# A change to a kernel

A Trainium2 kernel in Tile for eight cores. Each change is traced through the code before it is run; then its result is given, and at the end why.

## The inputs

From the reference program:

~~~python
kernel_name = 'mk_flamingo_gated_d1_seqx_r4_c88f54'
~~~

The reference program's inputs, by name, type and shape, before any split over the cores:

~~~text
x: bfloat16 [32, 112, 256]
ctx_1024: bfloat16 [32, 375, 256]
g_xattn: bfloat16 [1]
g_ffn: bfloat16 [1]
L0_xattn_Wq: bfloat16 [256, 256]
L0_xattn_bq: bfloat16 [256]
L0_xattn_Wk: bfloat16 [256, 256]
L0_xattn_bk: bfloat16 [256]
L0_xattn_Wv: bfloat16 [256, 256]
L0_xattn_bv: bfloat16 [256]
L0_xattn_Wo: bfloat16 [256, 256]
L0_xattn_bo: bfloat16 [256]
L0_xattn_w1: bfloat16 [64, 3]
L0_xattn_b1: bfloat16 [64]
L0_xattn_w2: bfloat16 [64, 64]
L0_xattn_b2: bfloat16 [64]
L0_xattn_w3: bfloat16 [1, 64]
L0_xattn_b3: bfloat16 [1]
L0_ffn_w_gate: bfloat16 [1024, 256]
L0_ffn_w_up: bfloat16 [1024, 256]
L0_ffn_w_down: bfloat16 [256, 1024]
~~~

## The kernel

This version passes the check below.

~~~python
import math
from contextlib import ExitStack
from concourse import mybir
from concourse.kernels.custom_comms.mesh import tile_mesh_allgather_device
AF = mybir.ActivationFunctionType
OP = mybir.AluOpType
AX = mybir.AxisListType
ET = mybir.EngineType
F32 = mybir.dt.float32
F16 = mybir.dt.float16
BF = mybir.dt.bfloat16
CORES = ("core_a", "core_b", "hbm")
GROUPS = [list(range(8))]
B, S, K, D, H, DK, G = 4, 112, 375, 256, 16, 16, 4
KP = 125
MAGIC = 1536.0
LOG_T_MIN, LOG_T_MAX = math.log(0.1), math.log(10.0)
LAG = 8
def input_shard_spec():
    return {
        "x": (CORES, None, None),
        "ctx_1024": (CORES, None, None),
        "L0_ffn_w_gate": (CORES, None),
        "L0_ffn_w_up": (CORES, None),
        "L0_ffn_w_down": (None, CORES),
    }
def kernel(tc, ins, outs):
    nc = tc.nc
    act = nc.scalar.activation
    ve, pe, gp = nc.vector, nc.tensor, nc.gpsimd
    out = outs[0]
    x_d, ctx_d = ins["x"], ins["ctx_1024"]
    with ExitStack() as es:
        cst = es.enter_context(tc.sbuf_pool(name="cst", bufs=1))
        rot = es.enter_context(tc.sbuf_pool(name="rot", bufs=2))
        sml = es.enter_context(tc.sbuf_pool(name="sml", bufs=4))
        psS = es.enter_context(tc.psum_pool(name="psS", bufs=1))
        psT = es.enter_context(tc.psum_pool(name="psT", bufs=3))
        psM = es.enter_context(tc.psum_pool(name="psM", bufs=3))
        es.enter_context(tc.manual_schedule(engines={ET.PE, ET.DVE, ET.Activation, ET.Pool}))
        def pm(shape=(128, 512), dt=F32):
            return psM.tile(list(shape), dt, name="pm", tag="pm")
        xs = cst.tile([S, B, D], BF, name="xs")
        cx = cst.tile([128, B, 3, D], BF, name="cx")
        w_sb = {n: cst.tile([128, 2, D], BF, name="w" + n) for n in ("Wq", "Wk", "Wv", "Wo")}
        def ldw(eng, n):
            eng.dma_start(out=w_sb[n][:], in_=ins["L0_xattn_" + n][:, :].rearrange("(a p) d -> p a d", p=128))
        def ldc(b):
            nc.sync.dma_start(out=cx[0:KP, b], in_=ctx_d[b, :, :].rearrange("(p t) d -> p t d", t=3))
        R_OFF = {}
        off = 0
        for n, sz in (("bq", 256), ("bk", 256), ("bv", 256), ("bo", 256), ("w1", 192), ("w3", 64),
                      ("b1", 64), ("b2", 64), ("b3", 1), ("gx", 1), ("gf", 1)):
            R_OFF[n] = (off, sz)
            off += sz
        rows = cst.tile([1, off + 1], BF, name="rows")
        def rw(n, a=0, e=None):
            o, sz = R_OFF[n]
            return rows[0:1, o + a:o + (sz if e is None else e)]
        warm = cst.tile([1, 2], F32, name="warm")
        ldc(0)
        ldw(nc.scalar, "Wk")
        for n in ("bk", "bq"):
            nc.scalar.dma_start(out=rw(n), in_=ins["L0_xattn_" + n][:].rearrange("(o f) -> o f", o=1))
        nc.sync.dma_start(out=xs[:, 0], in_=x_d[0, :, :])
        ldw(nc.sync, "Wq")
        ve.memset(warm[:], 0.0)
        act(warm[:, 0:1], warm[:, 1:2], AF.Exp)
        nc.sync.dma_start(out=xs[:, 1:B], in_=x_d[1:B, :, :].rearrange("b t d -> t b d"))
        ldc(1)
        ldw(nc.sync, "Wv")
        for n in ("bv", "bo", "b1", "b2", "b3"):
            nc.sync.dma_start(out=rw(n), in_=ins["L0_xattn_" + n][:].rearrange("(o f) -> o f", o=1))
        nc.sync.dma_start(out=rw("w1"), in_=ins["L0_xattn_w1"][:, :].flatten().rearrange("(o f) -> o f", o=1))
        nc.sync.dma_start(out=rw("w3"), in_=ins["L0_xattn_w3"][:, :])
        nc.sync.dma_start(out=rw("gx"), in_=ins["g_xattn"][:].rearrange("(o f) -> o f", o=1))
        nc.sync.dma_start(out=rw("gf"), in_=ins["g_ffn"][:].rearrange("(o f) -> o f", o=1))
        w2s = cst.tile([64, 64], BF, name="w2s")
        nc.sync.dma_start(out=w2s[:], in_=ins["L0_xattn_w2"][:, :])
        ldw(nc.sync, "Wo")
        fw = cst.tile([128, 3, D], BF, name="fw")
        nc.sync.dma_start(out=fw[:, 0, :], in_=ins["L0_ffn_w_gate"][:, :])
        nc.sync.dma_start(out=fw[:, 1, :], in_=ins["L0_ffn_w_up"][:, :])
        nc.sync.dma_start(out=fw[:, 2, :].rearrange("p (a f) -> p a f", a=2),
                          in_=ins["L0_ffn_w_down"][:, :].rearrange("(a p) f -> p a f", p=128))
        ldc(2)
        ldc(3)
        idn = cst.tile([128, 128], BF, name="idn")
        gp.memset(idn[:], 0.0)
        gp.affine_select(out=idn[:], in_=idn[:], compare_op=OP.not_equal, fill=1.0, base=0,
                         pattern=[[-1, 128]], channel_multiplier=1)
        wqT = cst.tile([128, 2, G, 4, 32], BF, name="wqT")
        wkT = cst.tile([128, 2, G, 4, 32], BF, name="wkT")
        ve.memset(wkT[:].rearrange("p a g j r -> p (a g j r)").bitcast(F32), 0.0)
        ve.memset(wqT[:].rearrange("p a g j r -> p (a g j r)").bitcast(F32), 0.0)
        mhalf = cst.tile([128, 4], F32, name="mhalf")
        gp.memset(mhalf[:], -0.5)
        pbq = cst.tile([1, 2, G, 4, 32], BF, name="pbq")
        ve.memset(pbq[:], 0.0)
        ve.memset(pbq[:, 1, :, :, 0:1], 1.0)
        ones_r = cst.tile([1, 128], BF, name="ones_r")
        ve.memset(ones_r[:], 1.0)
        ones_k = cst.tile([128, 1], BF, name="ones_k")
        ve.memset(ones_k[:], 1.0)
        idx = cst.tile([128, 113], BF, name="idx")
        gp.tensor_copy(idx[0:S, 0:S], idn[0:S, 0:S])
        gp.memset(idx[0:S, S:S + 1], 1.0)
        hm = cst.tile([128, 4], F32, name="hm")
        gp.memset(hm[:], 1.0 / K)
        gp.affine_select(out=hm[:], in_=hm[:], compare_op=OP.is_ge, fill=0.0, base=0,
                         pattern=[[-32, 4]], channel_multiplier=1)
        gp.affine_select(out=hm[:], in_=hm[:], compare_op=OP.is_ge, fill=0.0, base=31,
                         pattern=[[32, 4]], channel_multiplier=-1)
        QT = cst.tile([128, B, G, 128], BF, name="QT")
        KT_ = cst.tile([128, B, G, 384], BF, name="KT")
        Mx = cst.tile([S, B, G, 4, 32], BF, name="Mx")
        V = cst.tile([128, B, 3, H, 17], BF, name="V")
        gp.memset(QT[:, :, :, S + 1:128], 0.0)
        gp.memset(KT_[:, :, :, K:384], 0.0)
        xn = cst.tile([S, B, D], BF, name="xn")
        st = cst.tile([S, B, 6], F32, name="st")
        mv = cst.tile([S, B, 2], F32, name="mv")
        rs = cst.tile([S, B], F32, name="rs")
        def ln1(b):
            ve.bn_stats(st[:, b, :], xs[:, b, :])
            ve.bn_aggr(mv[:, b, :], st[:, b, :])
        def ln1r(b):
            gp.tensor_scalar(rs[:, b:b + 1], mv[:, b, 1:2], 1e-5, None, OP.add)
            gp.tensor_tensor(rs[:, b:b + 1], rs[:, b:b + 1], mhalf[0:S, 0:1], OP.pow)
        def ln1n(b):
            ve.tensor_scalar(xn[:, b, :], xs[:, b, :], mv[:, b, 0:1], rs[:, b:b + 1], OP.subtract, OP.mult)
        wvT = cst.tile([128, 2, D], BF, name="wvT")
        woT = cst.tile([128, 2, D], BF, name="woT")
        wT = {"Wq": wqT, "Wk": wkT, "Wv": wvT, "Wo": woT}
        def w_tr(n):
            p = pm((128, 2, 256), BF)
            for kt in range(2):
                for ob in range(2):
                    pe.transpose(p[:, kt, ob * 128:ob * 128 + 128], w_sb[n][:, ob, kt * 128:kt * 128 + 128], idn[:])
            return p
        def pad_view(w):
            return w[:].rearrange("p a g j r -> p a (g j) r")[:, :, :, 1:17]
        cTs = [cst.tile([128, 2, K], BF, name=f"cT{i}") for i in range(2)]
        def c_tr(b):
            p = pm((128, 2, 3, 126), BF)
            for a in range(2):
                for t in range(3):
                    pe.transpose(p[:, a, t, 0:KP], cx[0:KP, b, t, a * 128:a * 128 + 128], idn[0:KP, 0:KP])
            return p
        ksum = cst.tile([128, B, G], F32, name="ksum")
        qsum = cst.tile([128, B, G], F32, name="qsum")
        a0 = cst.tile([128, B, G, 4], BF, name="a0")
        cb = cst.tile([128, 24], F32, name="cb")
        xT_ = [cst.tile([128, 2, 113], BF, name=f"xT{i}") for i in range(2)]
        def x_tr(b):
            p = pm((128, 2, 113))
            for a in range(2):
                pe.matmul(p[:, a, :], lhsT=xn[:, b, a * 128:a * 128 + 128], rhs=idx[0:S, :], start=True, stop=True)
            return p
        def k_proj(b, g):
            pk = pm((128, K))
            cT = cTs[b % 2]
            for a in range(2):
                pe.matmul(pk[:], lhsT=wkT[:, a, g].rearrange("p j r -> p (j r)"), rhs=cT[:, a, :],
                          start=(a == 0), stop=(a == 1))
            act(KT_[:, b, g, 0:K], pk[:], AF.Identity, bias=cb[:, 4 + g:5 + g], accum_out=ksum[:, b, g:g + 1])
        def q_proj(b):
            pq = pm((128, G, 113))
            for g in range(G):
                for a in range(2):
                    pe.matmul(pq[:, g, :], lhsT=wqT[:, a, g].rearrange("p j r -> p (j r)"), rhs=xT_[b % 2][:, a, :],
                              start=(a == 0), stop=(a == 1))
            ve.tensor_tensor(QT[:, b, :, 0:113], pq[:], cb[:, 0:4].unsqueeze(2).to_broadcast([128, G, 113]), OP.add)
        def v_proj(b, t):
            pv = pm((128, 256))
            for a in range(2):
                pe.matmul(pv[0:KP, :], lhsT=cTs[b % 2][:, a, t * KP:t * KP + KP], rhs=wvT[:, a, :], start=(a == 0), stop=(a == 1))
            act(V[0:KP, b, t, :, 1:17], pv[0:KP, :].rearrange("p (h d) -> p h d", d=16), AF.Copy)
        def means(b):
            gp.tensor_tensor(qsum[:, b, :], QT[:, b, :, S], cb[:, 16:20], OP.add)
            gp.tensor_tensor(qsum[:, b, :], qsum[:, b, :], ksum[:, b, :], OP.mult)
            gp.tensor_tensor(a0[:, b], qsum[:, b, :].unsqueeze(2).to_broadcast([128, G, 4]),
                             hm[:].unsqueeze(1).to_broadcast([128, G, 4]), OP.mult)
        def project(b):
            ln1(b)
            ln1r(b)
            yield
            p = c_tr(b)
            ve.tensor_copy(cTs[b % 2][:].rearrange("p a (t k) -> p a t k", t=3), p[:, :, :, 0:KP])
            yield
            ln1n(b)
            yield
            yield
            k_proj(b, 0)
            yield
            p = x_tr(b)
            act(xT_[b % 2][:], p[:], AF.Copy)
            yield
            k_proj(b, 1)
            yield
            q_proj(b)
            yield
            k_proj(b, 2)
            yield
            k_proj(b, 3)
            yield
            for t in range(3):
                v_proj(b, t)
                yield
            means(b)
            xcb(b)
        ln1(0)
        p = w_tr("Wk")
        act(pad_view(wkT), p[:].rearrange("p a (h d) -> p a h d", d=16), AF.Copy)
        ln1r(0)
        p = c_tr(0)
        ve.tensor_copy(cTs[0][:].rearrange("p a (t k) -> p a t k", t=3), p[:, :, :, 0:KP])
        for i, n in enumerate(("bq", "bk")):
            gp.tensor_copy(pbq[:, i].rearrange("o g j r -> o (g j) r")[:, :, 1:17],
                           rw(n).rearrange("o (h d) -> o h d", d=16))
        p = w_tr("Wq")
        ve.tensor_copy(pad_view(wqT), p[:].rearrange("p a (h d) -> p a h d", d=16))
        ln1n(0)
        pb = pm((128, 16))
        for i in range(2):
            for g in range(G):
                pe.matmul(pb[:, i * 4 + g:i * 4 + g + 1], lhsT=pbq[0:1, i, g].rearrange("o j r -> o (j r)"),
                          rhs=ones_r[0:1, 0:1], start=True, stop=True)
        ve.tensor_copy(cb[:, 0:8], pb[:, 0:8])
        ve.tensor_scalar(cb[:, 16:20], cb[:, 0:4], float(S - 1), None, OP.mult)
        k_proj(0, 0)
        p = x_tr(0)
        ve.tensor_copy(xT_[0][:], p[:])
        k_proj(0, 1)
        q_proj(0)
        gp.memset(Mx[:].rearrange("p b g j r -> p (b g j r)").bitcast(F32), 0.0)
        gp.memset(V[:, :, :, :, 0], 1.0)
        E1 = [cst.tile([128, 4, 3, 128], BF, name=f"e1_{i}") for i in range(3)]
        E2 = [cst.tile([128, 4, 3, 128], BF, name=f"e2_{i}") for i in range(2)]
        EA = [cst.tile([128, 4, 3, 128], BF, name=f"ea_{i}") for i in range(3)]
        for t in E1 + E2 + EA:
            gp.memset(t[:, :, :, S:128], 0.0)
        idh = cst.tile([128, 128], F16, name="idh")
        gp.tensor_copy(idh[:], idn[:])
        ones_f = cst.tile([128, 128], F32, name="ones_f")
        gp.memset(ones_f[:], 1.0)
        mag = cst.tile([128, 2], F32, name="mag")
        gp.memset(mag[:, 0:1], MAGIC)
        mone = cst.tile([64, 16], F32, name="mone")
        gp.memset(mone[:], -1.0)
        gp.memset(mag[:, 1:2], -MAGIC)
        xc = cst.tile([S, B, D], F32, name="xc")
        cv = cst.tile([S, 256], F32, name="cv")
        tg = cst.tile([128, 2], F32, name="tg")
        w1b = cst.tile([128, 3, 64], BF, name="w1b")
        w3b = cst.tile([64, 128], BF, name="w3b")
        w2T = cst.tile([64, 64], BF, name="w2T")
        bvb = cst.tile([128, 2, S], BF, name="bvb")
        def xcb(b):
            gp.tensor_tensor(xc[:, b, :], xs[:, b, :], cv[:], OP.add)
        def rest_of_setup():
            k_proj(0, 2)
            yield
            k_proj(0, 3)
            yield
            p = w_tr("Wv")
            act(wvT[:], p[:], AF.Copy)
            yield
            for t in range(3):
                v_proj(0, t)
                yield
            p = w_tr("Wo")
            act(woT[:], p[:], AF.Copy)
            yield
            pb = pm((128, 512))
            for a in range(2):
                pe.matmul(pb[:, a:1 + a], lhsT=rw("bv", a * 128, a * 128 + 128), rhs=ones_r[0:1, 0:1], start=True, stop=True)
            pe.matmul(pb[0:64, 2:3], lhsT=rw("b1"), rhs=ones_r[0:1, 0:1], start=True, stop=True)
            pe.matmul(pb[0:64, 3:4], lhsT=rw("b2"), rhs=ones_r[0:1, 0:1], start=True, stop=True)
            w1r = rw("w1").rearrange("o (d f) -> o f d", f=3)
            pe.matmul(pb[0:64, 4:5], lhsT=w1r[:, 2, :], rhs=ones_r[0:1, 0:1], start=True, stop=True)
            o0 = R_OFF["b3"][0]
            pe.matmul(pb[:, 5:8], lhsT=ones_r[0:1, :], rhs=rows[0:1, o0:o0 + 3], start=True, stop=True)
            pe.matmul(pb[:, 16:208], lhsT=ones_r[0:1, :], rhs=rw("w1"), start=True, stop=True)
            pe.matmul(pb[0:64, 208:336], lhsT=rw("w3"), rhs=ones_r[0:1, :], start=True, stop=True)
            ve.tensor_copy(cb[:, 8:10], pb[:, 0:2])
            ve.tensor_copy(cb[0:64, 10:13], pb[0:64, 2:5])
            ve.tensor_copy(cb[:, 13:16], pb[:, 5:8])
            pw1 = pb[:, 16:208].rearrange("p (d f) -> p f d", f=3)
            ve.tensor_copy(w1b[:, 0, :], pw1[:, 0, :])
            ve.tensor_scalar(w1b[:, 1, :], pw1[:, 1, :], -1.0, None, OP.mult)
            ve.tensor_scalar(w1b[:, 2, :], pw1[:, 2, :], 4.0 / (K - 1), None, OP.mult)
            ve.tensor_copy(w3b[:], pb[0:64, 208:336])
            yield
            p2 = pm((64, 64), BF)
            pe.transpose(p2[:], w2s[:], idn[0:64, 0:64])
            ve.tensor_copy(w2T[:], p2[:])
            gp.tensor_scalar(cb[0:64, 20:21], cb[0:64, 12:13], -1.0 / (K * (K - 1)), None, OP.mult)
            gp.tensor_tensor(cb[0:64, 20:21], cb[0:64, 20:21], cb[0:64, 10:11], OP.add)
            gp.tensor_scalar(cb[0:64, 20:21], cb[0:64, 20:21], 4.0 * S, None, OP.mult)
            act(tg[:], cb[:, 14:16], AF.Tanh)
            ve.tensor_copy(bvb[:], cb[:, 8:10].unsqueeze(2).to_broadcast([128, 2, S]))
            yield
            pc = pm((S, 256))
            for a in range(2):
                pe.matmul(pc[:], lhsT=bvb[:, a, :], rhs=woT[:, a, :], start=(a == 0), stop=False)
            pe.matmul(pc[:], lhsT=ones_r[0:1, 0:S], rhs=rw("bo"), start=False, stop=True)
            ve.tensor_scalar(cv[:], pc[:], tg[0:S, 0:1], None, OP.mult)
            yield
            means(0)
            xcb(0)
        asum = cst.tile([128, 4], F32, name="asum")
        allsum = cst.tile([128, 8, 4], F32, name="allsum")
        tsum = cst.tile([128, 4], F32, name="tsum")
        wa = cst.tile([128, 4], F32, name="wa")
        wth = cst.tile([128, 2, 4], F32, name="wth")
        wq3 = cst.tile([128, 768], BF, name="wq3")
        wn3 = cst.tile([128, 3, 256], BF, name="wn3")
        wt3 = cst.tile([128, 3, 256], BF, name="wt3")
        wall = cst.tile([128, 8, 768], BF, name="wall")
        def ffn_weights():
            ve.memset(asum[:, 3:4], 0.0)
            ve.tensor_reduce(asum[:, 0:3], fw[:], AX.X, OP.add, apply_absolute_value=True)
            yield
            tile_mesh_allgather_device(tc, allsum[:], asum[:], "R p f -> S p R f", replica_groups=GROUPS)
            for _ in range(12):
                yield
            ve.tensor_reduce(tsum[:], allsum[:].rearrange("p r f -> p f r"), AX.X, OP.add)
            pt = pm((128, 4))
            pe.matmul(pt[:], lhsT=ones_f[:], rhs=tsum[:], start=True, stop=True)
            yield
            ve.tensor_scalar(wa[:], pt[:], 1.0 / 262144.0, 1e-5, OP.mult, OP.max)
            ve.tensor_scalar(wth[:, 0, :], wa[:], 0.5, None, OP.mult)
            ve.tensor_scalar(wth[:, 1, :], wa[:], -0.5, None, OP.mult)
            yield
            for k in range(3):
                ve.tensor_scalar(wn3[:, k], fw[:, k], wth[:, 1, k:k + 1], None, OP.is_lt)
                ve.scalar_tensor_tensor(wt3[:, k], fw[:, k], wth[:, 0, k:k + 1], wn3[:, k], OP.is_gt, OP.subtract)
                yield
            pw = pm((128, 768), BF)
            for k in range(3):
                for a in range(2):
                    pe.transpose(pw[:, k * 256 + a * 128:k * 256 + a * 128 + 128], wt3[:, k, a * 128:a * 128 + 128], idn[:])
            act(wq3[:], pw[:], AF.Copy)
            yield
            tile_mesh_allgather_device(tc, wall[:], wq3[:], "R p f -> S p R f", replica_groups=GROUPS)
        QA = cst.tile([128, B, G, S], BF, name="QA")
        Q2 = cst.tile([128, B, G, S], BF, name="Q2")
        vstat = cst.tile([S, B, H], BF, name="vstat")
        def s_half(u, half):
            b, g = divmod(u, G)
            ps = psS.tile([128, 2, 512], F32, name="s", tag="s")
            for jj in range(2):
                j = 2 * half + jj
                pe.matmul(ps[:, jj, 0:K], lhsT=QT[32 * j:32 * j + 32, b, g, :], rhs=KT_[32 * j:32 * j + 32, b, g, 0:K],
                          start=True, stop=True)
            ve.tensor_reduce(Mx[:, b, g, 2 * half:2 * half + 2, 0], ps[0:S, :, 0:K], AX.X, OP.max, negate=True)
        def m_tr(u):
            b, g = divmod(u, G)
            p = pm((128, S))
            pe.matmul(p[:], lhsT=Mx[:, b, g].rearrange("p j r -> p (j r)"), rhs=idn[0:S, 0:S], start=True, stop=True)
            ve.tensor_tensor(QA[:, b, g, :], p[:], QT[:, b, g, 0:S], OP.add)
        def t_all(src, u, dst, scale):
            b, g = divmod(u, G)
            for j in range(4):
                p = psT.tile([128, 3, S], F32, name="t", tag="t")
                for t in range(3):
                    pe.matmul(p[:, t, :], lhsT=KT_[32 * j:32 * j + 32, b, g, t * KP:t * KP + 128],
                              rhs=src[32 * j:32 * j + 32, b, g, :], start=True, stop=True)
                act(dst[:, j, :, 0:S], p[:], AF.Exp, scale=scale)
        def square(u, half):
            e1, e2 = E1[u % 3], E2[u % 2]
            eng = gp if half == 0 else ve
            sl = slice(2 * half, 2 * half + 2)
            eng.tensor_tensor(e2[:, sl, :, 0:S], e1[:, sl, :, 0:S], e1[:, sl, :, 0:S], OP.mult)
        def sums_av(u, v):
            p = pm((128, 4, 20))
            if u is not None:
                bu, gu = divmod(u, G)
                for i, e in enumerate((E1[u % 3], E2[u % 2])):
                    for j in range(4):
                        for t in range(3):
                            c = 18 * i
                            pe.matmul(p[:, j, c:c + 1], lhsT=e[0:KP, j, t, :], rhs=ones_k[0:KP], start=(t == 0), stop=(t == 2))
            if v is not None:
                bv, gv = divmod(v, G)
                ea = EA[v % 3]
                for j in range(4):
                    for t in range(3):
                        pe.matmul(p[:, j, 1:18], lhsT=ea[0:KP, j, t, :], rhs=V[0:KP, bv, t, 4 * gv + j, :], start=(t == 0), stop=(t == 2))
            r = sml.tile([S, 4, 2], F32, name="sr")
            lo, hi = (0 if u is not None else 1), (2 if v is not None else 1)
            ve.reciprocal(r[:, :, lo:hi], p[0:S, :, lo:hi])
            return p, r
        def sums_av_post(u, v, p, r):
            if u is not None:
                bu, gu = divmod(u, G)
                r2 = sml.tile([S, 4], F32, name="sr2")
                ve.tensor_tensor(r2[:], p[0:S, :, 18], r[:, :, 0], OP.mult)
                gp.tensor_tensor(vstat[:, bu, 4 * gu:4 * gu + 4], r2[:], r[:, :, 0], OP.mult)
            if v is not None:
                bv, gv = divmod(v, G)
                ve.tensor_tensor(ob_[bv % 2][:, 64 * gv:64 * gv + 64].rearrange("p (j d) -> p j d", d=16), p[0:S, :, 2:18],
                                 r[:, :, 1].unsqueeze(2).to_broadcast([S, 4, 16]), OP.mult)
        AS = [0.254829592, -0.284496736, 1.421413741, -1.453152027, 1.061405429]
        def gelu(p, bias, sc, o):
            t_ = lambda n: sml.tile([64, 16], F32, name=n)
            z, ax, tt, e, sq, acc, m = (t_(n) for n in ("gz", "gax", "gtt", "ge", "gsq", "gacc", "gm"))
            if sc == 1.0:
                ve.tensor_scalar(z[:], p[:], 1.0 / (4.0 * S), bias, OP.mult, OP.add)
            else:
                ve.tensor_scalar(z[:], p[:], bias, None, OP.add)
            yield
            ve.scalar_tensor_tensor(ax[:], z[:], -1.0, z[:], OP.mult, OP.max)
            yield
            ve.tensor_scalar(tt[:], ax[:], 0.3275911 / math.sqrt(2.0) / sc, 1.0, OP.mult, OP.add)
            ve.tensor_tensor(sq[:], ax[:], ax[:], OP.mult)
            act(e[:], sq[:], AF.Exp, scale=-0.5 / (sc * sc))
            yield
            ve.reciprocal(tt[:], tt[:])
            ve.tensor_scalar(acc[:], tt[:], AS[4], None, OP.mult)
            yield
            ve.scalar_tensor_tensor(acc[:], acc[:], AS[3], tt[:], OP.add, OP.mult)
            ve.scalar_tensor_tensor(m[:], ax[:], -0.5, e[:], OP.mult, OP.mult)
            ve.scalar_tensor_tensor(acc[:], acc[:], AS[2], tt[:], OP.add, OP.mult)
            yield
            ve.scalar_tensor_tensor(acc[:], acc[:], AS[1], tt[:], OP.add, OP.mult)
            ve.scalar_tensor_tensor(acc[:], acc[:], AS[0], tt[:], OP.add, OP.mult)
            yield
            ve.tensor_tensor(acc[:], acc[:], m[:], OP.mult)
            ve.scalar_tensor_tensor(o[:], z[:], 0.0, acc[:], OP.max, OP.add)
            yield
        def gelu_p(p, bias, sc, o):
            t_ = lambda n: sml.tile([64, 16], F32, name=n)
            z, m0, ax, tt, e, sq, acc = (t_(n) for n in ("gz", "gm", "gax", "gtt", "ge", "gsq", "gacc"))
            if sc == 1.0:
                ve.tensor_scalar(z[:], p[:], 1.0 / (4.0 * S), bias, OP.mult, OP.add)
            else:
                ve.tensor_scalar(z[:], p[:], bias, None, OP.add)
            gp.tensor_tensor(sq[:], z[:], z[:], OP.mult)
            gp.tensor_scalar(m0[:], z[:], 0.0, None, OP.max)
            gp.tensor_scalar(ax[:], m0[:], 2.0, None, OP.mult)
            gp.tensor_tensor(ax[:], ax[:], z[:], OP.subtract)
            gp.tensor_scalar(tt[:], ax[:], 0.3275911 / math.sqrt(2.0) / sc, 1.0, OP.mult, OP.add)
            gp.tensor_tensor(tt[:], tt[:], mone[:], OP.pow)
            yield
            yield
            act(e[:], sq[:], AF.Exp, scale=-0.5 / (sc * sc))
            gp.tensor_scalar(acc[:], tt[:], -0.5 * AS[4], -0.5 * AS[3], OP.mult, OP.add)
            for c in (AS[2], AS[1], AS[0]):
                gp.tensor_tensor(acc[:], acc[:], tt[:], OP.mult)
                gp.tensor_scalar(acc[:], acc[:], -0.5 * c, None, OP.add)
            gp.tensor_tensor(tt[:], tt[:], ax[:], OP.mult)
            yield
            gp.tensor_tensor(acc[:], acc[:], tt[:], OP.mult)
            gp.tensor_tensor(acc[:], acc[:], e[:], OP.mult)
            gp.tensor_tensor(o[:], m0[:], acc[:], OP.add)
            yield
            yield
        def mlp(b):
            p = pm((64, 16))
            pe.matmul(p[:], lhsT=w1b[:, 0, :], rhs=a0[:, b].rearrange("p g j -> p (g j)"), start=True, stop=False)
            pe.matmul(p[:], lhsT=w1b[0:S, 1, :], rhs=Mx[:, b, :, :, 0].rearrange("p g j -> p (g j)"), start=False, stop=False)
            pe.matmul(p[:], lhsT=w1b[0:S, 2, :], rhs=vstat[:, b, :], start=False, stop=True)
            h1 = sml.tile([64, 16], BF, name="gh")
            gl = gelu if b == B - 1 else gelu_p
            yield from gl(p, cb[0:64, 20:21], 4.0 * S, h1)
            yield
            p = pm((64, 16))
            pe.matmul(p[:], lhsT=w2T[:], rhs=h1[:], start=True, stop=True)
            h2 = sml.tile([64, 16], BF, name="gh")
            yield from gl(p, cb[0:64, 11:12], 1.0, h2)
            yield
            p = pm((128, G))
            h2v = h2[:].rearrange("p (g j) -> p j g", j=4)
            for j in range(4):
                pe.matmul(p[32 * j:32 * j + 32, :], lhsT=w3b[:, 32 * j:32 * j + 32], rhs=h2v[:, j, :], start=True, stop=True,
                          tile_position=(0, 32 * j))
            lt = sml.tile([128, G], F32, name="lt")
            ve.tensor_scalar(lt[:], p[:], cb[:, 13:14], LOG_T_MIN, OP.add, OP.max)
            ve.tensor_scalar(lt[:], lt[:], LOG_T_MAX, None, OP.min)
            c = sml.tile([128, G], F32, name="c")
            act(c[:], lt[:], AF.Exp, scale=-1.0)
            yield
            ve.scalar_tensor_tensor(Q2[:, b], QA[:, b], 0.5, c[:].unsqueeze(2).to_broadcast([128, G, S]), OP.mult, OP.mult)
        ob_ = [cst.tile([S, D], BF, name=f"ob{i}") for i in range(2)]
        yall = cst.tile([S, B, 8, D], BF, name="yall")
        def ffn(b):
            o = ob_[b % 2]
            p = pm((128, 2, S), BF)
            for a in range(2):
                pe.transpose(p[:, a, :], o[:, a * 128:a * 128 + 128], idn[0:S, 0:S])
            oT = rot.tile([128, 2, S], BF, name="oT")
            act(oT[:], p[:], AF.Copy)
            yield
            p = pm((S, 256))
            for a in range(2):
                pe.matmul(p[:], lhsT=oT[:, a, :], rhs=woT[:, a, :], start=(a == 0), stop=(a == 1))
            x1 = rot.tile([S, D], F32, name="x1")
            ve.scalar_tensor_tensor(x1[:], p[:], tg[0:S, 0:1], xc[:, b, :], OP.mult, OP.add)
            yield
            s_ = sml.tile([S, 6], F32, name="fs")
            m_ = sml.tile([S, 2], F32, name="fm")
            ve.bn_stats(s_[:], x1[:])
            ve.bn_aggr(m_[:], s_[:])
            r_ = sml.tile([S, 1], F32, name="r_")
            gp.tensor_scalar(r_[:], m_[:, 1:2], 1e-5, None, OP.add)
            gp.tensor_tensor(r_[:], r_[:], mhalf[0:S, 0:1], OP.pow)
            xm = rot.tile([S, D], F32, name="xm")
            ve.tensor_scalar(xm[:], x1[:], m_[:, 0:1], None, OP.subtract)
            yield
            am = sml.tile([S, 1], F32, name="am")
            ve.tensor_reduce(am[:], xm[:], AX.X, OP.max, apply_absolute_value=True)
            yield
            a1 = sml.tile([S, 1], F32, name="a1")
            ve.tensor_scalar(a1[:], am[:], r_[:], 1e-5, OP.mult, OP.max)
            ia = sml.tile([S, 1], F32, name="ia")
            ve.reciprocal(ia[:], a1[:])
            f1 = sml.tile([S, 1], F32, name="f1")
            ve.tensor_scalar(f1[:], ia[:], r_[:], 127.0, OP.mult, OP.mult)
            ths = sml.tile([S, 1], F32, name="ths")
            kap = sml.tile([S, 1], F32, name="kap")
            gp.tensor_scalar(ths[:], a1[:], wa[0:S, 0:1], 0.5 / 127.0, OP.mult, OP.mult)
            gp.tensor_scalar(kap[:], a1[:], wa[0:S, 1:2], 1.0 / 127.0, OP.mult, OP.mult)
            gp.tensor_tensor(kap[:], kap[:], ths[:], OP.mult)
            yield
            xq = rot.tile([S, D], F16, name="xq")
            ve.tensor_scalar(xq[:], xm[:], f1[:], MAGIC, OP.mult, OP.add)
            yield
            p = pm((128, 2, S), F16)
            for a in range(2):
                pe.transpose(p[:, a, :], xq[:, a * 128:a * 128 + 128], idh[0:S, 0:S])
            xqT = rot.tile([128, 2, S], BF, name="xqT")
            act(xqT[:], p[:], AF.Identity, bias=mag[:, 1:2])
            yield
            h = rot.tile([S, 1024], F32, name="h")
            hx = sml.tile([S, 2], F32, name="hx")
            yield
            for c in range(4):
                cs = slice(256 * c, 256 * c + 256)
                p = pm((S, 2, 256))
                for k in range(2):
                    for a in range(2):
                        pe.matmul(p[:, k, :], lhsT=xqT[:, a, :],
                                  rhs=wall[:, 2 * c:2 * c + 2, 256 * k + 128 * a:256 * k + 128 * a + 128],
                                  start=(a == 0), stop=(a == 1))
                th = rot.tile([S, 256], F32, name="th")
                act(th[:], p[:, 0, :], AF.Tanh, scale=ths[:])
                yield
                hg = rot.tile([S, 256], F32, name="hg")
                ve.scalar_tensor_tensor(hg[:], th[:], 1.0, p[:, 0, :], OP.add, OP.mult)
                ve.tensor_tensor(h[:, cs], hg[:], p[:, 1, :], OP.mult)
                if c % 2:
                    ve.tensor_reduce(hx[:, c // 2:c // 2 + 1], h[:, 256 * c - 256:256 * c + 256], AX.X, OP.max, apply_absolute_value=True)
            yield
            a2 = sml.tile([S, 1], F32, name="a2")
            ve.tensor_scalar(a2[:], hx[:, 0:1], hx[:, 1:2], kap[:], OP.max, OP.mult)
            ve.tensor_scalar(a2[:], a2[:], 1e-5, None, OP.max)
            ia2 = sml.tile([S, 1], F32, name="ia2")
            ve.reciprocal(ia2[:], a2[:])
            f2 = sml.tile([S, 1], F32, name="f2")
            ve.tensor_scalar(f2[:], ia2[:], kap[:], 127.0, OP.mult, OP.mult)
            dd = sml.tile([S, 1], F32, name="dd")
            gp.tensor_scalar(dd[:], a2[:], wa[0:S, 2:3], 1.0 / 127.0, OP.mult, OP.mult)
            gp.tensor_tensor(dd[:], dd[:], tg[0:S, 1:2], OP.mult)
            yield
            hq = rot.tile([S, 1024], F16, name="hq")
            if b == B - 1:
                ve.tensor_scalar(hq[:, 0:512], h[:, 0:512], f2[:], MAGIC, OP.mult, OP.add)
            else:
                act(hq[:, 0:512], h[:, 0:512], AF.Identity, scale=f2[:], bias=mag[0:S, 0:1])
            yield
            act(hq[:, 512:1024], h[:, 512:1024], AF.Identity, scale=f2[:], bias=mag[0:S, 0:1])
            yield
            hT = rot.tile([128, 8, S], BF, name="hT")
            for c in range(2):
                p = pm((128, 4, S), F16)
                for k in range(4):
                    kk = 4 * c + k
                    pe.transpose(p[:, k, :], hq[:, 128 * kk:128 * kk + 128], idh[0:S, 0:S])
                if c == 0 and b == B - 1:
                    ve.tensor_scalar(hT[:, 0:4, :], p[:], MAGIC, None, OP.subtract)
                else:
                    act(hT[:, 4 * c:4 * c + 4, :], p[:], AF.Identity, bias=mag[:, 1:2])
                yield
            p = pm((S, 256))
            for k in range(8):
                pe.matmul(p[:], lhsT=hT[:, k, :], rhs=wall[:, k, 512:768], start=(k == 0), stop=(k == 7))
            y = rot.tile([S, D], BF, name="y")
            ve.scalar_tensor_tensor(y[:], p[:], dd[:], x1[:], OP.mult, OP.add)
            tile_mesh_allgather_device(tc, yall[:, b], y[:], "R p f -> S p R f", replica_groups=GROUPS)
            nc.sync.dma_start(out=out[:, :, :].rearrange("(r b) t d -> b t r d", b=B)[b], in_=yall[:, b])
        chains = []
        NU = B * G
        def tick():
            for c in list(chains):
                if next(c, 0) == 0:
                    chains.remove(c)
        for u in range(NU + LAG + 1):
            v = u - LAG
            if u == 0:
                chains.append(rest_of_setup())
            if u < NU and u % G == 1 and u // G + 1 < B:
                chains.append(project(u // G + 1))
            if u == 3:
                chains.append(ffn_weights())
            in_ = lambda i: 0 <= i < NU
            if in_(u):
                s_half(u, 0)
            if in_(u - 1):
                t_all(QA, u - 1, E1[(u - 1) % 3], 0.25)
                square(u - 1, 0)
            tick()
            pu, pv = (u - 2 if in_(u - 2) else None), (v - 1 if in_(v - 1) else None)
            if pu is not None or pv is not None:
                pp = sums_av(pu, pv)
            tick()
            if pu is not None or pv is not None:
                sums_av_post(pu, pv, *pp)
            if pu is not None and pu % G == G - 1:
                chains.append(mlp(pu // G))
            if pv is not None and pv % G == G - 1:
                chains.append(ffn(pv // G))
            tick()
            if in_(u):
                s_half(u, 1)
            if in_(v):
                t_all(Q2, v, EA[v % 3], 1.0)
            if in_(u - 1):
                square(u - 1, 1)
            tick()
            tick()
            if in_(u):
                m_tr(u)
            tick()
        while chains:
            tick()
~~~

## The check

Each version is built for the chip and then run in the instruction-level simulator with its race detector on. The run must end, and the outputs must be finite and agree with the reference within bounds. A version can fail by a data race, a semaphore race, a deadlock, NaN or inf, wrong values, a read of memory that it has not written, or a refusal by the build. The simulator fills memory that was never written with NaN and refuses most reads of bytes that still belong to an earlier tile. Tile gives a tile its slot at its first write; tiles of one tag take their slots in the order in which the code first writes them, while other ready work may be reordered; a deadlock over slots is found when the kernel is built.

## Change 1, to the kernel above

~~~diff
--- before.py
+++ after.py
@@ -35,8 +35,8 @@
         rot = es.enter_context(tc.sbuf_pool(name="rot", bufs=2))
         sml = es.enter_context(tc.sbuf_pool(name="sml", bufs=4))
         psS = es.enter_context(tc.psum_pool(name="psS", bufs=1))
-        psT = es.enter_context(tc.psum_pool(name="psT", bufs=3))
-        psM = es.enter_context(tc.psum_pool(name="psM", bufs=3))
+        psT = es.enter_context(tc.psum_pool(name="psT", bufs=2))
+        psM = es.enter_context(tc.psum_pool(name="psM", bufs=2))
         es.enter_context(tc.manual_schedule(engines={ET.PE, ET.DVE, ET.Activation, ET.Pool}))
         def pm(shape=(128, 512), dt=F32):
             return psM.tile(list(shape), dt, name="pm", tag="pm")
@@ -360,17 +360,19 @@
             p = pm((128, S))
             pe.matmul(p[:], lhsT=Mx[:, b, g].rearrange("p j r -> p (j r)"), rhs=idn[0:S, 0:S], start=True, stop=True)
             ve.tensor_tensor(QA[:, b, g, :], p[:], QT[:, b, g, 0:S], OP.add)
-        def t_all(src, u, dst, scale):
+        def t_all(src, u, dst, scale, halves):
             b, g = divmod(u, G)
-            for j in range(4):
-                p = psT.tile([128, 3, S], F32, name="t", tag="t")
+            for half in halves:
+                p = psT.tile([128, 2, 512], F32, name="t", tag="t")
                 for t in range(3):
-                    pe.matmul(p[:, t, :], lhsT=KT_[32 * j:32 * j + 32, b, g, t * KP:t * KP + 128],
-                              rhs=src[32 * j:32 * j + 32, b, g, :], start=True, stop=True)
-                act(dst[:, j, :, 0:S], p[:], AF.Exp, scale=scale)
+                    for jj in range(2):
+                        j = 2 * half + jj
+                        pe.matmul(p[:, jj, t * S:t * S + S], lhsT=KT_[32 * j:32 * j + 32, b, g, t * KP:t * KP + 128],
+                                  rhs=src[32 * j:32 * j + 32, b, g, :], start=True, stop=True)
+                act(dst[:, 2 * half:2 * half + 2, :, 0:S], p[:, :, 0:3 * S].rearrange("p h (t q) -> p h t q", t=3), AF.Exp, scale=scale)
         def square(u, half):
             e1, e2 = E1[u % 3], E2[u % 2]
-            eng = gp if half == 0 else ve
+            eng = gp if half == 1 else ve
             sl = slice(2 * half, 2 * half + 2)
             eng.tensor_tensor(e2[:, sl, :, 0:S], e1[:, sl, :, 0:S], e1[:, sl, :, 0:S], OP.mult)
         def sums_av(u, v):
@@ -608,8 +610,8 @@
             if in_(u):
                 s_half(u, 0)
             if in_(u - 1):
-                t_all(QA, u - 1, E1[(u - 1) % 3], 0.25)
-                square(u - 1, 0)
+                t_all(QA, u - 1, E1[(u - 1) % 3], 0.25, (1, 0))
+                square(u - 1, 1)
             tick()
             pu, pv = (u - 2 if in_(u - 2) else None), (v - 1 if in_(v - 1) else None)
             if pu is not None or pv is not None:
@@ -625,9 +627,9 @@
             if in_(u):
                 s_half(u, 1)
             if in_(v):
-                t_all(Q2, v, EA[v % 3], 1.0)
+                t_all(Q2, v, EA[v % 3], 1.0, (0, 1))
             if in_(u - 1):
-                square(u - 1, 1)
+                square(u - 1, 0)
             tick()
             tick()
             if in_(u):
~~~

### Trace

1. The hunks in order.
 - Pools: `psT` goes from `bufs=3` to `bufs=2`, and `psM` from `bufs=3` to `bufs=2`. Tag "pm" now has two slots for every `pm()` caller.
 - `t_all`: takes `halves`. Its tile grows to `[128, 2, 512]` F32 (two banks); six matmuls fill it and one Exp covers two heads.
 - `square`: half 1 now runs on `gp` and half 0 on `ve`.
 - First call site: `t_all(QA, ..., (1, 0))`, then `square(u - 1, 1)`.
 - Second call sites: `t_all(Q2, ..., (0, 1))` and `square(u - 1, 0)`.

2. PSUM space. `psS` has one tile of 2·512·4 = 4096 B, so 2 banks. `psT` has 2 tiles of 2 banks, so 4. `psM` has 2 tiles; the largest, `(128, 768)` BF at 1536 B and `(128, 512)` F32 at 2048 B, each take one bank, so 2. The sum is 8 banks of 2 KiB, which is exactly 16 KiB per partition. It fits.

3. Do the new `t_all` matmuls put two row tiles in one bank? With half=1, jj=0 gives j=2 (rows 64-95) into `p[:, 0, ...]`, and jj=1 gives j=3 (rows 96-127) into `p[:, 1, ...]`. Each jj is 512 F32, one whole bank, so the two row tiles write different banks. The Trainium skill on PSUM names different row tiles in one bank × quadrant as a collision; `p[:, jj, ...]` keeps them apart. Columns run t·112 to t·112+112, at most 336, inside 512. Each matmul is a complete group with `start=True`, on columns disjoint from its neighbours, so clearing bits in the bank loses no partial sum.

4. Is the Exp operand right? The input `p[:, :, 0:3*S]` viewed "p h t q" is [128, 2, 3, 112], with steps 512, 112, 1. The output `dst[:, 2*half:2*half+2, :, 0:S]` is [128, 2, 3, 112]. Shapes match; ScalarE may read PSUM and write SBUF, and three free dims fit.

5. `square`: `gp` now reads E1 heads 2-3 after both Exps are issued, and half 1 is written first by `(1, 0)`. Half 0 is squared on `ve` later in the same u. Both operands are SBUF BF tiles, so Pool may touch them. `sums_av` reads E2 at the next u, after both calls. Every element of E2 is still written. The values are unchanged.

6. Now the two "pm" slots. Which tiles stay live across a `tick()`? `sums_av` writes p and takes `r`; then `tick()` runs; then `sums_av_post` reads `p[0:S, :, 18]` on DVE. So that tile (A) is held across tick 2 of every u. `ffn_weights` also holds `pt`: it is written before a `yield` and read by `ve.tensor_scalar(wa[:], pt[:], ...)` after it. `ffn` holds its `(S, 2, 256)` tile across the yield after the Tanh. The question is whether tick 2 ever first-writes two further "pm" tiles, the second with a DVE consumer.

7. Run the chains by hand; each u has six ticks.
 - `rest_of_setup` starts at u=0 and ends in u=1, tick 5.
 - `project(1)` starts at u=1 tick 1. Steps: 1 ln1, 2 c_tr, 3 ln1n, 4 empty, 5 k0, 6 x_tr, 7 k1, 8 q, 9 k2, 10 k3, 11-13 v, 14 means. Step 14 falls at u=3 tick 2, where it ends.
 - u=2 tick 2: A live, and `q_proj(1)` takes one more. Two slots suffice.
 - u=3 tick 2: `project(1)` does means, `ffn_weights` does its first gather. No pm.
 - u=4 tick 2: `ffn_weights` only yields. No pm.

8. `ffn_weights` is appended at u=3 before tick 1. Step 1 (the reduce) is u=3 tick 1. Step 2 is the gather plus the first of 12 loop yields, at u=3 tick 2. The twelfth yield is step 13. Six steps in u=3 and six in u=4 bring step 13 to u=5 tick 1. Step 14, `pt = pm((128, 4))` and its matmul, is therefore u=5 tick 2. Step 15, the read of `pt`, is u=5 tick 3.

9. u=5 also meets `u % G == 1 and u // G + 1 < B` (2 < 4), so `project(2)` is appended behind `ffn_weights`. Its step 1 (ln1, ln1r) is tick 1; its step 2, `p = c_tr(b)` followed by `ve.tensor_copy(cTs[b % 2]...)`, is tick 2. So in u=5, with pu=3:
 - `sums_av(3, None)`: tile A, PE, then `ve.reciprocal`.
 - tick 2, `ffn_weights`: tile B (`pt`), last read in tick 3.
 - tick 2, `project(2)`: tile C (`c_tr`), then the DVE copy of C.
 - `sums_av_post`: DVE reads A.
 - tick 3: DVE reads B.

10. Slots: A and B occupy both. C's first transpose on PE needs A or B released. A is released after `ve.tensor_tensor(r2[:], p[0:S, :, 18], ...)`; B after the `wa` instruction. Both are DVE instructions issued after `ve.tensor_copy(cTs[0]..., p[...])`, which needs C written. PE waits for DVE and DVE waits for PE: a cycle. With three slots A, B and C sat side by side, and the next pm came after A's last read, which explains why the earlier counts worked.

11. Can reordering break the cycle? The kernel enters `tc.manual_schedule(engines={ET.PE, ET.DVE, ET.Activation, ET.Pool})`. Both engines in the cycle are named there, so their order should be the code's order, and the DVE copy stays ahead of the reads of A and B. The body of `manual_schedule` is not printed. If DVE were free to take `sums_av_post` first, A would be freed. The name and engine list speak against that.

12. Remaining places. The `ffn` tile held across a yield raises the same exposure: written in tick 1, followed by `sums_av` and then any chain ahead of `ffn` in the list that takes a pm in tick 2. These come later than u=5. For `psT`, each tile is read by the Exp directly after its matmuls, so two slots there close without a wait on later work. `s_half` still uses its own `psS` slot and reads it at once.

13. Weighing. Space, banks, operands and the engine swap in `square` are sound. The first fault is at u=5, tick 2: three "pm" tiles live at once against `bufs=2`, with the third one's DVE reader placed ahead of the reads that free the others. In code order this is certain, and a slot deadlock should be found when the kernel is built. The only doubt is how strictly the manual order holds.

Verdict before the run: it deadlocks (chance of passing: 6 in 100).

### Result

The version deadlocked.

~~~text
concourse.bass_interp.DeadlockException: Deadlock detected!
Tile pm_710 (needed by I-711, InstMatmult from kernel.py::148) is waiting for a slot of tag 'pm' (without tag= or offset=, a tile's tag is its name) of pool 'psM' (bufs=2); all of that tag's slots are held by pm_680, pm_708.
If the tiles on a line above must be live at the same time, raise bufs= for their tag or give some of them another tag.
Core 0, ins I-712, InstMatmult from kernel.py::148 deadlocked waiting for instruction I-711, InstMatmult from kernel.py::148 to start in instruction I-712
Core 0, ins I-713, InstMatmult from kernel.py::148 deadlocked waiting for instruction I-711, InstMatmult from kernel.py::148 to start in instruction I-713
Core 0, ins I-715, InstMatmult from kernel.py::148 deadlocked waiting for instruction I-712, InstMatmult from kernels/tile_own_d
~~~

## Trying a fix

Step 9 of the trace found this: pm_680 is its tile A from `sums_av`, pm_708 its tile B `pt`, and pm_710 its tile C, wanted by I-711, the first transpose of `c_tr` (`kernel.py::148`). The repair supplies a third "pm" slot; that also covers the `ffn` tile of step 12.

~~~diff
--- before.py
+++ after.py
@@ -36,6 +36,6 @@
         sml = es.enter_context(tc.sbuf_pool(name="sml", bufs=4))
         psS = es.enter_context(tc.psum_pool(name="psS", bufs=1))
-        psT = es.enter_context(tc.psum_pool(name="psT", bufs=2))
-        psM = es.enter_context(tc.psum_pool(name="psM", bufs=2))
+        psT = es.enter_context(tc.psum_pool(name="psT", bufs=1))
+        psM = es.enter_context(tc.psum_pool(name="psM", bufs=3))
         es.enter_context(tc.manual_schedule(engines={ET.PE, ET.DVE, ET.Activation, ET.Pool}))
         def pm(shape=(128, 512), dt=F32):
~~~

Tag "pm" gets back the three slots that sufficed before, and the change alters no order of its tiles. PSUM then holds 2 + 2 + 3 = 7 of 8 banks. The one "t" slot is safe: each Exp reads its tile before the next tile's matmuls in code order, so PE waits only on earlier work. The two-head Exp and the swapped squares stay. A second fault hidden behind the deadlock is the remaining risk, and a small one. Chance of passing: 94 in 100.

The patched version passed the check.

The run confirms that three "pm" slots remove the deadlock in the check, and the wide Exp and swapped squares pass with them; the patched version was not run on a chip. The patch cures the fault. It gives up the change's `psM` count and `psT`'s second slot, so matmuls into the next "t" tile wait for the previous Exp. Reading `pt` into `wa` before its `yield` is another place to mend, not run.

## Why change 1 failed

A tile takes its slot at its first write and keeps it until its last use, read or write. A wait for a slot cannot end when every release stands, on an in-order engine, behind the reader of the waiting tile. The first write is stated in the section on the check; that the slots were still held is in the message; the place of the releases is the code's order under `manual_schedule`. Before the change, `bufs=3` gave the three overlapping tiles a slot each.

On a chip. The build stops while the instructions are being ordered, so no program exists and nothing reaches a chip.

The trace in hindsight. The verdict before the run was right. Steps 8 to 10 decided it, and their ticks and tiles recount exactly. One detail is false: step 6 has the `sums_av` tile held across tick 2 of every u, but at u = 0 and u = 1 both `pu` and `pv` are None and no such tile exists; nothing turns on it. Step 11 rested on the unprinted body of `manual_schedule`; the deadlock bears out that DVE was not reordered out of the cycle.

Step 12 left its `ffn` exposure unrun. Recounted, the gate tile with c = 2 is the one written in tick 1 (u = 14 for `ffn(0)`). Chains appended earlier have ended by then: `project(3)` at u = 11, tick 2, and `mlp(1)` at u = 11, tick 4. So no chain stands ahead of it there. The patched version still holds the `sums_av` tile across tick 2, with a third slot beside it, and its run ended.

To carry over. When a change cuts `bufs` of a tag shared by interleaved generators, list, tick by tick, each tile whose last read comes after a later `yield` or `tick()`. Then check whether the next first write needs a slot whose release stands behind that write's own reader on an in-order engine.
